# A change to a kernel

A Trainium2 kernel in raw Bass. Each change is traced through the code before it is run; then its result is given, and at the end why.

## The inputs

From the reference program:

~~~python
kernel_name = 'mk_macaron_d1_jaxref_r4_8cde1e'
~~~

The reference program's inputs, by name, type and shape:

~~~text
L0_attn_x: float32 [2, 2048, 256]
L0_attn_in_proj_w: float32 [1024, 256]
L0_attn_conv_w: float32 [512, 4]
L0_attn_conv_b: float32 [512]
L0_attn_x_proj_w: float32 [96, 512]
L0_attn_dt_proj_w: float32 [512, 64]
L0_attn_dt_proj_b: float32 [512]
L0_attn_A_log: float32 [512, 16]
L0_attn_D: float32 [512]
L0_attn_out_proj_w: float32 [256, 512]
L0_attn_c_fc_w: float32 [512, 256]
L0_attn_c_proj_w: float32 [256, 512]
L0_ffn_gate_w: float32 [8, 256]
L0_ffn_gate_b: float32 [8]
L0_ffn_W1: float32 [8, 256, 1024]
L0_ffn_b1: float32 [8, 1024]
L0_ffn_W2: float32 [8, 1024, 256]
L0_ffn_b2: float32 [8, 256]
~~~

## The kernel

This version passes the check below. Parts that the changes do not touch are left out, as marked.

~~~python
import math
import concourse.bass as bass
from concourse import mybir
from contextlib import ExitStack
FP32 = mybir.dt.float32
FP32R = mybir.dt.float32r
BF16 = mybir.dt.bfloat16
U32 = mybir.dt.uint32
ALU = mybir.AluOpType
ACT = mybir.ActivationFunctionType
AX = mybir.AxisListType
P = 128
TOKENS, D = 4096, 256
BATCH = 2
TT = TOKENS // P
DK = D // P
EXPERTS, FF, TOPK = 8, 1024, 2
CAP = 640
ROWS_E = TOPK * CAP
BLOCKS = EXPERTS * ROWS_E // P
# ... lines 21 to 31 left out
CT = 512
CTT = CT // P
MCH = TOKENS // CT
# ... lines 35 to 41 left out
C_CW, C_CB, C_DB, C_D, C_AL, C_ALL = 0, 4, 5, 6, 7, 7 + DS
def sem_maker(nc, C, tag):
    def get(name, own=False):
        full = f"{tag}_{name}" if own else f"{tag[0]}_{name}"
        if full not in C["sems"]:
            C["sems"][full] = C["whole"].enter_context(nc.semaphore(full))
        return C["sems"][full]
    return get
def buf_maker(nc, ctx, tag):
    return lambda name, shape, dt=FP32: ctx.enter_context(nc.sbuf_tensor(f"{tag}_{name}", shape, dt))
def chain(eng, sem, before=0):
# ... lines 53 to 58 left out
def choose(V, dve, link, C, B, ts, shifted, exp_ok, calls):
    n = ts.stop - ts.start
    bc = lambda a: a.unsqueeze(2).to_broadcast([P, n, EXPERTS])
    lg, pr, w1, red, oh, top = B["lg"][:, ts, :], B["pr"][:, ts, :], B["w1"][:, ts, :], B["red"][:, :, ts], B["oh"][:, :, ts, :], B["top"][:, :, ts]
# ... lines 63 to 78 left out
def route(nc, tag, X, C, PS, R, raw, W1, W2, xrows, sums, x_dram):
    ctx = ExitStack()
    with ctx:
        sem, sb = sem_maker(nc, C, tag), buf_maker(nc, ctx, tag)
        st = sb("stats", [P, TT, 6])
        small = sb("small", [P, 6, TT])
        mean, rstd, dif, mhalf = small[:, 0, :], small[:, 1, :], small[:, 2, :], small[:, 3, :]
        NX = 4
        xn = sb("xn", [P, NX, 4, D])
        xnT = sb("xnT", [P, 2, DK, 4 * P])
        lg = sb("lg", [P, TT, EXPERTS])
        pr = sb("pr", [P, TT, EXPERTS])
        w1 = sb("w1", [P, TT, EXPERTS])
        w2 = sb("w2", [P, TT, EXPERTS])
        red = sb("red", [P, 4, TT])
# ... lines 94 to 99 left out
        base = sb("base", [P, TOPK, EXPERTS])
# ... lines 101 to 115 left out
        inlow = sb("inlow", [P, NH, GT, TOPK, P], BF16)
        hot = sb("hot", [P, NH, TOPK, GT, BLOCKS])
        inblock = sb("inblock", [P, NH, TOPK, GT, 2, BLOCKS], BF16)
# ... lines 119 to 124 stand in the diff
        xn_ok, tp_ok, xnT_ok, lgp_ok, lg_ok = sem("xn_ok"), sem("tp_ok"), sem("xnT_ok"), sem("lgp_ok"), sem("lg_ok")
        sh_ok, ex_ok, ohb_ok, cum_ok = sem("sh_ok"), sem("ex_ok"), sem("ohb_ok"), sem("cum_ok")
        xn_out, xn_free = [sem(f"xn_out{g}") for g in range(NX)], sem("xn_free")
# ... lines 128 to 136 left out
        def _(sp):
            if x_dram is not None:
                for q in range(4):
                    sp.dma_start(X[:, q * Q:(q + 1) * Q, :],
                                 x_dram[q * Q * P:(q + 1) * Q * P, :].rearrange("(t p) d -> p t d", p=P)).then_inc(x_in[q], 16)
            def store(h):
                for g in range(NX):
                    sp.wait_ge(xn_ok, h * NX + (g + 1))
                    sp.dma_start(xrows[bass.ds(h * (NX * 4 * P) + g * 4 * P, 4 * P), 0:D].rearrange("(t p) d -> p t d", p=P),
                                 xn[:, g, :, :]).then_inc(xn_out[g], 16)
            if x_dram is not None:
                for h in range(HALVES):
                    for q in (2 * h, 2 * h + 1):
                        sp.wait_ge(x_in[q], 16)
                        sp.sem_inc(x_ready, 1)
                    if h > 0:
                        for g in range(NX):
                            sp.wait_ge(xn_out[g], h * 16)
                            sp.sem_inc(xn_free, 1)
                    store(h)
                for g in range(NX):
                    sp.wait_ge(xn_out[g], HALVES * 16)
            for q in range(4):
                load_quarter(sp, W1, W2, raw, 0, q).then_inc(sem_maker(nc, C, "e" + tag[1])(f"wraw{q}"), 16)
            for q in range(QUARTERS):
                sp.dma_start(sums[q * Q * P:(q + 1) * Q * P, :].rearrange("(t p) d -> p t d", p=P),
                             X[:, q * Q:(q + 1) * Q, :]).then_inc(based, 16)
            sp.wait_ge(w_ok, 1)
# ... lines 165 to 176 stand in the diff
            dve.sem_inc(xn_free, XN0)
            link(V.memset(red[:, 0, :], 0.0))
            def normed(out, t):
                return V.tensor_scalar(out, X[:, bass.ds(t, 1), :].rearrange("p o d -> p (o d)"),
                                       mean[:, bass.ds(t, 1)], rstd[:, bass.ds(t, 1)], ALU.subtract, ALU.mult)
# ... lines 182 to 215 left out
                link(V.tensor_tensor(lg[:, :, :], lg[:, :, :], C["gb"][:, :].unsqueeze(1).to_broadcast([P, TT, EXPERTS]), ALU.add))
# ... lines 217 to 231 left out
            V.tensor_copy(R["rows"][:, :], kept[:, 0, :])
# ... lines 233 to 274 left out
        def _(gp):
# ... lines 276 to 279 left out
            gp.wait_ge(counted, 1)
# ... lines 281 to 284 left out
            for q in range(QUARTERS if x_dram is not None else 0):
                gp.wait_ge(var_ok, q + 1)
                rs = rstd[:, bass.ds(q * Q, Q)]
                G.tensor_tensor(rs, rs, mhalf[:, 0:Q], ALU.pow).then_inc(rstd_ok, 1)
            gp.wait_ge(counted, 2)
            gp.wait_ge(place_ok, 1)
            for i in range(TT // (NH * GT)):
                for g in range(NH):
                    gp.wait_ge(hot_used, i * NH + (g + 1))
                    for c in range(TOPK):
                        t = bass.ds(i * (NH * GT) + g * GT, GT)
                        last = G.tensor_tensor(hot[:, g, c, :, :], count[:, 0:BLOCKS].unsqueeze(1).to_broadcast([P, GT, BLOCKS]),
                                               high[:, c, t].unsqueeze(2).to_broadcast([P, GT, BLOCKS]), ALU.subtract)
                    last.then_inc(apart_ok, 1)
        @block.scalar
        def _(act):
            if x_dram is not None:
                for h in range(HALVES):
                    for pair in range(0, NX, 2):
                        for g in range(2):
                            act.wait_ge(tp_ok, h * NX + (pair + g + 1 + TP0))
                            nc.scalar.activation(xnT[:, g, :, :], PS[:, 2 * g:2 * g + 2, :], ACT.Copy).then_inc(xnT_ok, 1)
                        for g in range(2):
                            act.wait_ge(lgp_ok, h * NX + (pair + g + 1))
                            nc.scalar.activation(lg[:, bass.ds(h * (NX * 4) + (pair + g) * 4, 4), :],
                                                 PS[:, 4 + g, 0:4 * EXPERTS].rearrange("p (t e) -> p t e", e=EXPERTS),
                                                 ACT.Copy).then_inc(lg_ok, 1)
                act.wait_ge(sh_ok, 1)
                nc.scalar.activation(lg[:, :, :], lg[:, :, :], ACT.Exp).then_inc(ex_ok, 1)
            for i in range(TT // (NH * GT)):
                for g in range(NH):
# ... lines 316 to 319 left out
                    nc.scalar.activation(one, one, ACT.Relu, scale=-1.0, bias=1.0).then_inc(abs_ok, 1)
                    act.wait_ge(abs_ok, i * (2 * NH) + (2 * g + 2))
                    nc.scalar.activation(inblock[:, g, :, :, 1, :].rearrange("p c a s -> p (c a) s"), one, ACT.Copy,
                                         scale=part_no[:, :]).then_inc(block_ok, 1)
        @block.tensor
# ... lines 325 to 330 stand in the diff
                        pe.wait_ge(xn_ok, h * NX + (pair + g + 1))
                        for k in range(DK):
                            for a in range(4):
                                last = nc.tensor.transpose(PS[:, 2 * g + k, a * P:(a + 1) * P],
                                                           xn[:, pair + g, a, k * P:(k + 1) * P], C["ident"][:, :])
                        last.then_inc(tp_ok, 1)
                    for g in range(2):
                        pe.wait_ge(xnT_ok, h * NX + (pair + g + 1))
                        pe.wait_ge(lg_ok, h * NX + (pair + g + 1))
# ... lines 340 to 369 left out
def experts(nc, tag, C, PS, R, raw, xrows, sums, W1, W2, b2):
    ctx = ExitStack()
    with ctx:
        sem, sb = sem_maker(nc, C, tag), buf_maker(nc, ctx, tag)
# ... lines 374 to 403 left out
        def chunks(eng, step):
# ... lines 405 to 483 left out
        def _(pe):
            M = nc.tensor.matmul
            pe.sem_inc(y_ok, Y0)
            def turn(i, c, first=False):
# ... lines 488 to 495 left out
            rows = [None]
# ... lines 497 to 522 left out
            def down_products(c, w):
                for t in range(CHT):
                    ts = slice(t * P, (t + 1) * P)
# ... lines 526 to 543 left out
        def _(act):
# ... lines 545 to 548 left out
            def rows(i, c):
                act.wait_ge(xT_ok, i * TURN + (c + 1))
                A(xh[:, c % 2, :, :].rearrange("p k c -> p (k c)"), PS[:, B_XT, :], ACT.Copy).then_inc(xh_ok, 1)
# ... lines 552 to 577 left out
        def _(dve):
# ... lines 579 to 584 left out
            def rows(i, c):
                dve.wait_ge(xh_ok, i * TURN + (c + 1))
                V.tensor_tensor(xl[:, c % 2, :, :].rearrange("p k c -> p (k c)"), PS[:, B_XT, :],
                                xh[:, c % 2, :, :].rearrange("p k c -> p (k c)").bitcast(FP32), ALU.subtract).then_inc(xl_ok, 1)
                if not (isinstance(i, int) and i == 0 and c == 0):
                    dve.wait_ge(picked, i * TURN + c)
                V.tensor_tensor(both_w[:, :, :], xin[:, c % CPE, :, D:D + TOPK],
                                R["pick"][:, bass.ds(i * (TURN * CHT) + c * CHT, CHT), :], ALU.mult).then_inc(part_w, 1)
                dve.wait_ge(part_w, i * TURN + (c + 1))
                V.tensor_tensor(wv[:, c % CPE, :], both_w[:, :, 0], both_w[:, :, 1], ALU.add).then_inc(picked, 1)
# ... lines 595 to 598 left out
            def bias_and_low(i, c):
                e2 = c // CPE
                def bias(pair):
# ... lines 602 to 646 left out
def mamba(nc, X, C, PS, sums, mamba_w, mamba_c, bc_dram, xrows):
    ctx = ExitStack()
    with ctx:
        sem, sb = sem_maker(nc, C, "m"), buf_maker(nc, ctx, "m")
# ... lines 651 to 661 left out
        mhalf = sb("mhalf", [P, 2, 2 * CTT])
# ... lines 663 to 670 left out
        xrT = sb("xrT", [P, DK, CT])
        hT = sb("hT", [P, DK, CT])
        XR = sb("XR", [P, CTT, D])
        XP = sb("XP", [P, CTT, D])
# ... lines 675 to 690 left out
        CALLS = [(0, 1), (1, 1)] + [(n, 2) for n in range(2, MCH, 2)]
# ... lines 692 to 701 left out
        yz_ok, xn_ok, sq_ok, v_ok, rs_ok, hr_ok, q_ok, xa_ok = (sem(n) for n in (
# ... lines 703 to 705 left out
        r_lg, r_pr, r_w1 = (by_tile(spare[a], EXPERTS) for a in range(3))
        r_st = by_tile(spare[3], 6)
        r_small = spare[0][:, TT * EXPERTS:TT * EXPERTS + 3 * TT].rearrange("p (n t) -> p n t", t=TT)
        r_mean, r_rstd, r_dif = (r_small[:, n, :] for n in range(3))
        r_red = spare[1][:, TT * EXPERTS:TT * EXPERTS + 3 * TT].rearrange("p (n t) -> p n t", t=TT)
        ROW_HOME = [(U, 0), (U, 1), (DTU, None), (DT, None)]
        def r_rows(c, t):
            home, par = ROW_HOME[c // 2]
            at = (c % 2) * 2 + t // 2
            both = home[:, at, :] if par is None else home[:, par, at, :]
# ... lines 716 to 727 stand in the diff
        STEPS = PAIRS * DS
        def on_pool(n, j):
            return j == 1 and n % 4 == 1
# ... lines 731 to 741 left out
        ON_PE, ON_ACT, ON_DVE, ON_POOL = range(4)
        _ = None
        LATE = {
# ... lines 745 to 748 left out
        EARLY = {
# ... lines 750 to 755 left out
        BACK = {
            ("g", 2): (1, 2, _, _), ("g", 3): (2, 3, _, _),
            ("out", 0): (4, 5, _, _), ("out", 1): (6, 7, _, _), ("sq", 0): (_, 8, _, _), ("v", 0): (_, _, _, 14),
            ("hr", 0): (_, 14, _, _), ("xa", 0): (_, _, _, 16), ("hT", 0): (15, 16, _, _), ("hT", 1): (16, 17, _, _), ("xa", 1): (_, _, _, 18),
            ("fc", 0): (20, 21, _, _), ("fc", 1): (23, 24, _, _), ("fc", 2): (24, 25, _, _), ("q", 0): (_, 25, _, _),
            ("fc", 3): (25, 26, _, _), ("q", 1): (_, 26, _, _), ("pj", 0): (27, 28, _, _), ("pj", 1): (28, 29, _, _),
        }
        RING = sorted((use for table in (LATE, EARLY, BACK) for use in table if table[use][ON_PE] is not None),
# ... lines 764 to 770 stand in the diff
            turn = k if use in LATE else k - 1 if use in EARLY else k + 1
            b = BANK[use]
            first, mid, last = (len(uses(t, b)) for t in ("first", "mid", "last"))
            if not isinstance(turn, int):
                return b, turn * mid + (first - mid) + uses("mid", b).index(use)
# ... lines 776 to 779 left out
        for n, (use, bank) in enumerate(
            [(("T", 0), 0), (("T", 1), 1), (("x", 0), 4), (("x", 1), 5), (("x", 2), 6), (("x", 3), 7),
             (("c", 0), 2), (("c", 1), 3), (("c", 2), 0), (("c", 3), 1), (("xp", 0), 4), (("dt", 0), 5), (("dt", 1), 0),
             (("z", 0), 2), (("z", 1), 3), (("z", 2), 6), (("z", 3), 7)]):
# ... lines 784 to 788 left out
        def bank(use, k, rows=P):
            return PS[0:rows, FIRST_BANK[use] if in_first(use, k) else BANK[use], :]
        def wait_written(eng, use, k):
            if in_first(use, k):
                eng.wait_ge(f_w, F_FIRST[use] + 1)
            else:
                b, n = so_far(use, k)
                eng.wait_ge(b_w[b], n + 1)
        def wait_read(eng, k, *wanted, into=None):
            if in_first(wanted[0], k):
                eng.wait_ge(f_r, max(F_FIRST[use] for use in wanted) + 1)
                return
            for b in range(2):
                of_bank = [use for use in wanted if BANK[use] == b]
                if of_bank and not (into and BANK[into] == b):
                    eng.wait_ge(b_r[b], so_far(max(of_bank, key=RING.index), k)[1] + 1)
        def written(use, k):
            return f_w if in_first(use, k) else b_w[BANK[use]]
        def read(use, k):
            return f_r if in_first(use, k) else b_r[BANK[use]]
        SEND_AT = 26
        def run(eng, turn, front, back, last_yz, between=lambda p: None):
            for p in FIRST:
                front(p, 0, 0)
            turn(0, 0, True, False)
            for k in range(1, MCH - 1):
                turn(k, k % 2, True, True)
            turn(MCH - 1, 1, False, True)
            last_yz()
# ... lines 818 to 830 stand in the diff
        def is_first(k):
            return isinstance(k, int) and k == 0
        def weights(at, width, tile, lo, n):
            return MW[:, at + tile * width + lo:at + tile * width + lo + n]
        @block.sync
        def _(sp):
            def load_sums(call):
                n, chunks = CALLS[call]
                sp.dma_start(X[:, n * CTT:(n + chunks) * CTT, :],
                             sums[n * CT:(n + chunks) * CT, :].rearrange("(t p) d -> p t d", p=P)).then_inc(landed[call], 16)
# ... lines 841 to 847 left out
            def load(k, p, s):
                n = p * DS + s
                for j, landed in ((0, b_in), (1, c_in)):
# ... lines 851 to 859 left out
                    sp.dma_start(BC[:, s % NBC, j, :], src.to_broadcast([P, CT])).then_inc(landed[s % NBC], 16)
            def send(k):
                wait_read(sp, k, ("xp", 0))
                sp.dma_start(bc_dram[bass.ds(k, 1), :, :, :].rearrange("o j s t -> (o j s) t"),
                             XD[DR:XPR, :]).then_inc(bc_out, 16)
            def front(p, k, par):
                if p == ("xp", 0):
                    send(k)
            def turn(k, par, has_front, has_back):
                sp.wait_ge(bc_out, k * 16 + 16)
                for p in range(PAIRS):
                    for s in range(DS):
                        load(k, p, s)
                        if p * DS + s == SEND_AT and has_front:
                            send(k + 1)
            run(sp, turn, front, lambda p, k, par: None, lambda: None)
            for c in range(MCH):
                sp.wait_ge(r_xn, c + 1)
                for h in range(2):
                    home, par = ROW_HOME[c // 2]
                    at = (c % 2) * 2 + h
# ... lines 881 to 887 stand in the diff
            pe.wait_ge(w_in, 16)
            def wait_free(use, k):
                if in_first(use, k):
                    same = [m for other, m in F_FIRST.items() if FIRST_BANK[other] == FIRST_BANK[use] and m < F_FIRST[use]]
                    if same:
                        pe.wait_ge(f_r, max(same) + 1)
                    return
                b, n = so_far(use, k)
                if isinstance(n, int) and n == 0:
                    pe.wait_ge(f_r, len(F_FIRST))
                else:
                    pe.wait_ge(b_r[b], n)
            def gated_turned(p, k):
                e = p[1]
                pe.wait_ge(yz_ok, k * 2 + (e // 2 + 1))
                for a in range(CTT):
                    last = nc.tensor.transpose(bank(p, k)[:, a * P:(a + 1) * P], YT[:, e % 2, a * P:(a + 1) * P], C["ident"][:, :])
                return last
            def front(p, k, par):
                kind, n = p
                if p not in RING:
                    return
                wait_free(p, k)
                if kind == "T":
                    pe.wait_ge(xr_ok, k + 1)
                    for t in range(CTT):
                        last = nc.tensor.transpose(bank(p, k)[:, t * P:(t + 1) * P], XR[:, t, n * P:(n + 1) * P], C["ident"][:, :])
                elif kind == "x":
                    wait_read(pe, k, ("T", 0), ("T", 1), into=p)
                    for d in range(DK):
                        last = M(bank(p, k), weights(W_IN, 2 * DI, d, n * P, P), xrT[:, d, :], start=(d == 0), stop=(d == DK - 1))
                elif kind == "z":
                    wait_read(pe, k, ("T", 0), ("T", 1), into=p)
                    for d in range(DK):
                        last = M(bank(p, k), xrT[:, d, n * P:(n + 1) * P], weights(W_IN, 2 * DI, d, DI, DI),
                                 start=(d == 0), stop=(d == DK - 1))
                elif kind == "g":
                    last = gated_turned(p, k)
                elif kind == "c":
                    pe.wait_ge(diag_ok, 1)
                    pe.wait_ge(tail_ok, k + 1)
                    wait_read(pe, k, ("x", n), into=p)
                    for t in range(DC):
                        last = M(bank(p, k), taps[:, n, t, :], XI[:, n, t:t + CT], start=(t == 0), stop=(t == DC - 1))
                elif kind == "xp":
                    pe.wait_ge(w_in2, 16)
                    pe.wait_ge(u_ok, k + 1)
                    for e in range(EK):
                        last = M(bank(p, k, XPR), weights(W_XP, XPR, e, 0, XPR), U[:, par, e, :], start=(e == 0), stop=(e == EK - 1))
                elif kind == "dt":
                    wait_read(pe, k, ("xp", 0), into=p)
                    last = M(bank(p, k), MW[0:DR, W_DT + n * P:W_DT + (n + 1) * P], XD[0:DR, :], start=True, stop=True)
                last.then_inc(written(p, k), 1)
            def back(p, k, par):
# ... lines 942 to 947 left out
                elif kind in ("out", "pj"):
                    at, src = (W_OUT, lambda e: T3[:, e:e + 1, :]) if kind == "out" else (W_PJ, hid)
                    if kind == "out":
                        wait_read(pe, k, ("g", 2), ("g", 3), into=p)
                        pe.wait_ge(xn_ok, k + 1)
                        rows = XP[:, 2 * n:2 * n + 2, :]
                    else:
                        pe.wait_ge(q_ok, k * 2 + 2)
                        pe.wait_ge(xa_ok, k * 2 + (n + 1 + XA0))
                        rows = X[:, bass.ds(k * CTT + 2 * n, 2), :]
# ... lines 958 to 962 left out
                elif kind == "hT":
                    pe.wait_ge(hr_ok, k + 1)
                    for t in range(CTT):
                        last = nc.tensor.transpose(bank(p, k)[:, t * P:(t + 1) * P], XR[:, t, n * P:(n + 1) * P], C["ident"][:, :])
                elif kind == "fc":
                    wait_read(pe, k, ("hT", 0), ("hT", 1), into=p)
# ... lines 969 to 979 stand in the diff
                                pe.wait_ge(f_r, len(F_FIRST))
                            else:
                                pe.wait_ge(yz_ok, k * 2 + p)
                            for j in range(2):
                                for a in range(CTT):
                                    ts = slice(a * P, (a + 1) * P)
                                    M(PS[:, B_Y + j, ts], U[:, par, 2 * p + j, ts], skip[:, 2 * p + j, :], start=(a == 0), stop=False)
                        for j in range(2):
                            wait_product(pe, k, n, j)
                            for a in range(CTT):
                                ts = slice(a * P, (a + 1) * P)
# ... lines 991 to 1034 stand in the diff
                return nc.scalar.activation(out, in_, func, **kw)
            def exp_set():
                act.preload_act_table_set("natural_log_exp_and_others")
            act.wait_ge(mc_in, 16)
            exp_set()
            F(A[:, :, :], mc[:, :, C_AL:C_AL + DS], ACT.Exp).then_inc(a_raw, 1)
            def row(k, t):
                return X[:, bass.ds(k * CTT + t, 1), :].rearrange("p o d -> p (o d)")
            def col(a, k, t):
                return a[:, bass.ds(k * CTT + t, 1)]
            def front(p, k, par):
# ... lines 1046 to 1060 left out
                elif kind == "c":
# ... lines 1062 to 1064 left out
                    F(U[:, par, n, :], bank(p, k), ACT.Silu if is_first(k) or n == EK - 1 else ACT.Identity,
                      bias=mc[:, n, C_CB:C_CB + 1]).then_inc(read(p, k), 1)
# ... lines 1067 to 1087 left out
                elif kind == "dt":
# ... lines 1089 to 1093 left out
                    bias = mc[:, n, C_DB:C_DB + 1]
# ... lines 1095 to 1106 left out
            def back(p, k, par):
# ... lines 1108 to 1135 left out
                elif kind == "q":
                    wait_read(act, k, ("fc", 2 * n), ("fc", 2 * n + 1))
                    F(hid(2 * n, 2), hid(2 * n, 2), ACT.Square).then_inc(q_ok, 1)
            def decay(k, p, s):
# ... lines 1140 to 1144 left out
                for j in range(2):
# ... lines 1146 to 1150 left out
                            wait_product(act, k, n - AHEAD, j)
                        act.wait_ge(kept, k * STEPS + (n - AHEAD + 1))
                    F(state(n, j), DT[:, e, :], ACT.Exp, scale=A[:, e, s:s + 1]).then_inc(dA_ok, 1)
# ... lines 1154 to 1159 stand in the diff
                        decay(k, 0, s)
                for p in range(PAIRS):
                    for s in range(DS):
                        n = p * DS + s
                        if n + AHEAD < STEPS:
                            decay(k, (n + AHEAD) // DS, (n + AHEAD) % DS)
                        elif has_front:
# ... lines 1167 to 1179 stand in the diff
            gp.sem_inc(xa_ok, XA0)
            def factors(call, n, chunks):
                sl = bass.ds(n * CTT, chunks * CTT)
                gp.wait_ge(var_ok, call + 1)
                G_.tensor_tensor(tk[:, 1:3, sl], tk[:, 1:3, sl], mhalf[:, :, 0:chunks * CTT], ALU.pow).then_inc(pow_ok, 1)
                gp.wait_ge(pow_ok, call * 3 + 1)
                G_.tensor_tensor(rrms[:, sl], rrms[:, sl], rstd[:, sl], ALU.mult).then_inc(pow_ok, 1)
                G_.tensor_tensor(shift[:, sl], nmean[:, sl], rstd[:, sl], ALU.mult).then_inc(pow_ok, 1)
                gp.wait_ge(pow_ok, call * 3 + 3)
                G_.tensor_tensor(rshift[:, sl], nmean[:, sl], rrms[:, sl], ALU.mult).then_inc(stat_ok, chunks)
            for call, (n, chunks) in enumerate(CALLS):
                factors(call, n, chunks)
            def front(p, k, par):
                kind, n = p
                es = slice(2 * n, 2 * n + 2)
                if kind == "add":
                    gp.wait_ge(sp_ln, k * 2 + (n + 1))
                    G_.tensor_tensor(DT[:, es, :], DT[:, es, :], sp1[:, :, :], ALU.add).then_inc(dt_ok, 1)
                elif kind == "du":
                    gp.wait_ge(u_ok, k + 1)
                    gp.wait_ge(dt_ok, k * 2 + (n + 1))
                    G_.tensor_tensor(DTU[:, es, :], DT[:, es, :], U[:, par, es, :], ALU.mult).then_inc(dtu_ok, 1)
            def back(p, k, par):
                kind, n = p
                if kind == "v":
                    gp.wait_ge(sq_ok, k + 1)
                    G_.tensor_tensor(ssq[:, :], ssq[:, :], eps[:, :], ALU.add).then_inc(v_ok, 1)
                    gp.wait_ge(v_ok, k + 1)
                    G_.tensor_tensor(ssq[:, :], ssq[:, :], mhalf[:, 0, 0:CTT], ALU.pow).then_inc(rs_ok, 1)
                elif kind == "xa":
                    wait_read(gp, k, ("out", n))
                    x = X[:, bass.ds(k * CTT + 2 * n, 2), :]
                    G_.tensor_tensor(x, x, XP[:, 2 * n:2 * n + 2, :], ALU.add).then_inc(xa_ok, 1)
            def power(n):
                ts = GROUPS[n]
                gp.wait_ge(r_var, n + 1)
                G_.tensor_tensor(r_rstd[:, ts], r_rstd[:, ts], mhalf[:, :, :].rearrange("p a b -> p (a b)")[:, 0:ts.stop - ts.start],
                                 ALU.pow).then_inc(r_pow, 1)
# ... lines 1218 to 1224 stand in the diff
                gp.wait_ge(c_in[n % NBC], k * (16 * STEPS // NBC) + 16 * (n // NBC + 1))
                if not (is_first(k) and n < NG):
                    gp.wait_ge(g_read, k * STEPS + (n - NG + 1))
                G_.tensor_tensor(G[:, n % NG, 1, :], HS[:, :], BC[:, n % NBC, 1, :], ALU.mult).then_inc(p_ok, 1)
            def turn(k, par, has_front, has_back):
                for p in range(PAIRS):
                    es = slice(2 * p, 2 * p + 2)
                    gp.wait_ge(dtu_ok, k * 2 + (p + 1))
                    for s in range(DS):
                        n = p * DS + s
                        gp.wait_ge(b_in[s % NBC], k * (16 * STEPS // NBC) + 16 * (n // NBC + 1))
                        if not (is_first(k) and n < 2):
                            gp.wait_ge(scanned, k * (2 * STEPS) + (2 * n - 2))
                        G_.tensor_tensor(dB[:, s % 2, :, :], DTU[:, es, :], BC[:, s % NBC, 0:1, :].to_broadcast([P, 2, CT]),
                                         ALU.mult).then_inc(dB_ok, 1)
                        if n >= 2 and on_pool(n - 2, 1):
                            weigh(k, n - 2)
# ... lines 1242 to 1247 stand in the diff
            link = chain(dve, dch)
            V.memset(mhalf[:, :, :], -0.5)
            V.memset(eps[:, :], RMS_EPS)
# ... lines 1251 to 1257 left out
            def tile(k, t, n=1):
                x = X[:, bass.ds(k * CTT + t, n), :]
                return x.rearrange("p o d -> p (o d)") if n == 1 else x
# ... lines 1261 to 1286 left out
                        V.tensor_scalar(taps[:, e, t, :], C["ident"][:, :], mc[:, e, C_CW + t:C_CW + t + 1], None, ALU.mult)
                    last = V.tensor_scalar(skip[:, e, :], C["ident"][:, :], mc[:, e, C_D:C_D + 1], None, ALU.mult)
# ... lines 1289 to 1305 left out
            def turn(k, par, has_front, has_back):
                for p in range(PAIRS):
                    for s in range(DS):
# ... lines 1309 to 1332 left out
                        V.tensor_tensor(ST[:, s, 2 * p:2 * p + last].bitcast(U32), PS[:, at:at + last, CT - 1].bitcast(U32),
                                        mask[:, bass.ds(k + 1, 1)].to_broadcast([P, last]), ALU.bitwise_and).then_inc(kept, 1)
# ... lines 1335 to 1339 left out
            R_LINKS = 6
            def row_statistics(n, ts):
                rlink = chain(dve, r_chain, n * R_LINKS)
                for t in range(ts.start, ts.stop):
                    if t == 6 * CTT:
                        wait_read(dve, 6, ("pj", 0), ("pj", 1))
                    elif t >= 7 * CTT and t % 2 == 0:
                        wait_read(dve, 7, ("pj", t // 2 % 2))
                    last = V.bn_stats(r_st[:, t, :], tile(t // CTT, t % CTT))
                rlink(last)
                m, rs, df, s = r_mean[:, ts], r_rstd[:, ts], r_dif[:, ts], r_st[:, ts, :]
# ... lines 1351 to 1409 stand in the diff
        keep = buf_maker(nc, ctx, "keep")
        X = keep("X", [P, TT, D])
        C = {
            "whole": ctx, "sems": {},
            "ident": keep("ident", [P, P]), "upper": keep("upper", [P, P], BF16), "onesb": keep("onesb", [P, P], BF16),
            "gate": keep("gate", [P, DK, EXPERTS]), "gb": keep("gb", [P, EXPERTS]), "rank": keep("rank", [P, EXPERTS]),
            "region": keep("region", [P, EXPERTS]), "b1": keep("b1", [P, EXPERTS * FK]),
            "oh": keep("oh", [P, TOPK, TT, EXPERTS]), "top": keep("top", [P, TOPK, TT]),
        }
        PS = ctx.enter_context(nc.psum_tensor("PS", [P, 8, 512], FP32))
        xrows = nc.dram_tensor("xrows", (TOKENS, D + TOPK), FP32, kind="Internal").ap()
        sums = nc.dram_tensor("sums", (TOKENS, D), FP32, kind="Internal").ap()
        setup(nc, C, gate, gate_b, b1)
        tokens_to_experts(nc, "0", X, C, PS, xrows, sums, w1, w2, b2, x)
        bc_dram = nc.dram_tensor("bc_rows", (MCH, 2, DS, CT), FP32, kind="Internal").ap()
# ... lines 1425 to 1427 left out
def tokens_to_experts(nc, n, X, C, PS, xrows, sums, w1, w2, b2, x_dram):
    ctx = ExitStack()
    with ctx:
        sb = buf_maker(nc, ctx, f"layer{n}")
        R = dict(token=sb("token", [P, BLOCKS], U32), dest=sb("dest", [P, BLOCKS], U32),
                 rows=sb("rows", [P, EXPERTS], U32), pick=sb("pick", [P, BLOCKS, TOPK]))
        raw = sb("raw", [P, 4, FF])
        route(nc, "r" + n, X, C, PS, R, raw, w1, w2, xrows, sums, x_dram)
        experts(nc, "e" + n, C, PS, R, raw, xrows, sums, w1, w2, b2)
def clear(nc, C, tags):
    numbers = sorted(h.num for name, h in C["sems"].items() if name.split("_")[0] in tags)
# ... lines 1439 to 1449 left out
        sem = sem_maker(nc, C, "s")
# ... lines 1451 to 1490 left out
        "gate": tiles(g("L0_ffn_gate_w").T),
# ... lines 1492 to 1512 left out
~~~

## The check

Each version is built for the chip and then run in the instruction-level simulator with its race detector on. The run must end, and the outputs must be finite and agree with the reference within bounds. A version can fail by a data race, a semaphore race, a deadlock, NaN or inf, wrong values, a read of memory that it has not written, or a refusal by the build. The simulator fills memory that was never written with NaN and refuses most reads of bytes that still belong to an earlier tile.

## Change 1, to the kernel above

~~~diff
--- before.py
+++ after.py
@@ -119,6 +119,8 @@
         tab = sb("tab", [P, 3, BLOCKS])
         zrow = sb("zrow", [P, 2 * BLOCKS], BF16)
         halves = sb("halves", [P, TT, TOPK])
+        ones = w1[:, 0:P // EXPERTS, :].rearrange("p t e -> p (t e)")
+        mean_set, mean_ok, centred = sem("mean_set"), sem("mean_ok"), sem("centred")
         x_in, x_ready, stat_ok = [sem(f"x_in{q}") for q in range(4)], sem("x_ready"), sem("stat_ok")
         zero_set, w_ok, w_out, based = sem("zero_set"), sem("w_ok"), sem("w_out"), sem("based")
         dch, var_ok, rstd_ok = sem("dch"), sem("var_ok"), sem("rstd_ok")
@@ -165,12 +167,19 @@
             sp.dma_start(xrows[:, D:D + TOPK].rearrange("(t p) c -> p t c", p=P), halves[:, :, :]).then_inc(w_out, 16)
             sp.wait_ge(based, 16 * QUARTERS)
             sp.wait_ge(w_out, 16)
+            if x_dram is None:
+                sp.wait_ge(sem_maker(nc, C, "m")("r_out"), MCH * 2 * 16)
         @block.vector
         def _(dve):
             V = nc.vector
             link = chain(dve, dch)
             V.memset(zrow[:, :], 0.0).then_inc(zero_set, 1)
             V.memset(mhalf, -0.5)
+            if x_dram is not None:
+                V.memset(ones[:, :], 1.0 / D).then_inc(mean_set, 1)
+                dve.wait_ge(mean_ok, 1)
+                V.tensor_tensor(C["gate"][:, :, :], C["gate"][:, :, :],
+                                PS[:, 6, 0:EXPERTS].unsqueeze(1).to_broadcast([P, DK, EXPERTS]), ALU.subtract).then_inc(centred, 1)
             V.memset(zcol[:, :], 1.0)
             V.memset(masks[:, 0, :], P - 1)
             V.memset(masks[:, 1, :], TOKENS - 1)
@@ -325,6 +334,12 @@
         def _(pe):
             pe.sem_inc(tp_ok, TP0)
             pe.sem_inc(lg_ok, LG0)
+            if x_dram is not None:
+                pe.wait_ge(mean_set, 1)
+                for k in range(DK):
+                    last = nc.tensor.matmul(PS[:, 6, 0:EXPERTS], ones[:, :], C["gate"][:, k, :], start=(k == 0), stop=(k == DK - 1))
+                last.then_inc(mean_ok, 1)
+                pe.wait_ge(centred, 1)
             for h in range(HALVES if x_dram is not None else 0):
                 for pair in range(0, NX, 2):
                     for g in range(2):
@@ -716,12 +731,17 @@
             return both[:, (t % 2) * D:(t % 2 + 1) * D]
         def r_turned(c):
             return xrT[:, :, :] if c % 2 == 0 else XI[:, 0:DK, 0:CT]
-        r_chain, r_var, r_pow, r_xn, r_T, r_xT, r_l, r_lg_ok = (sem(n) for n in (
-            "r_chain", "r_var", "r_pow", "r_xn", "r_T", "r_xT", "r_l", "r_lg_ok"))
+        ROWS_AT = {
+            ("T", 0): (0, 0), ("T", 1): (0, 1), ("x", 0): (0, None), ("x", 1): (1, 0), ("c", 0): (1, 1), ("x", 2): (1, None),
+            ("c", 1): (2, 0), ("x", 3): (2, 1), ("c", 3): (2, None), ("c", 2): (3, 0), ("z", 0): (3, 1), ("xp", 0): (3, None),
+            ("dt", 0): (4, 0), ("dt", 1): (4, 1), ("z", 1): (4, None), ("z", 2): (5, 0), ("z", 3): (5, 1),
+        }
+        r_chain, r_var, r_pow, r_xn, r_T, r_xT, r_l = (sem(n) for n in (
+            "r_chain", "r_var", "r_pow", "r_xn", "r_T", "r_xT", "r_l"))
         r_shift, r_exp, r_out, r_dch = (sem(n) for n in ("r_shift", "r_exp", "r_out", "r_dch"))
-        R_T, R_L = (2, 4), (6, 7)
+        R_T, R_L = {6: 2, 7: 4}, {5: 6, 6: 7, 7: 2}
         GROUPS = [slice(0, 4 * CTT), slice(4 * CTT, 7 * CTT), slice(7 * CTT, TT)]
-        CHOSEN = [slice(0, 4 * CTT), slice(4 * CTT, TT)]
+        CHOSEN = [slice(0, 7 * CTT), slice(7 * CTT, TT)]
         block = ctx.enter_context(nc.Block())
         B_H, B_Y, AHEAD = 2, 6, 2
         PAIRS = EK // 2
@@ -764,7 +784,7 @@
                       key=lambda use: [table[use][ON_PE] for table in (LATE, EARLY, BACK) if use in table][0])
         BANK = {use: n % 2 for n, use in enumerate(RING)}
         def uses(turn, bank):
-            late, early, back = turn not in ("end",), turn in ("first", "mid"), turn in ("mid", "last", "end")
+            late, early, back = turn not in ("end",), turn not in ("end",), turn in ("mid", "last", "end")
             return [use for use in RING if BANK[use] == bank and (
                 (late and use in LATE) or (early and use in EARLY) or (back and use in BACK))]
         def so_far(use, k):
@@ -818,13 +838,16 @@
             for p in BACK:
                 between(p)
                 back(p, MCH - 1, 1)
-        def items(engine, n, k, par, has_front, has_back, front, back):
+        def items(engine, n, k, par, has_front, has_back, front, back, rows=lambda p: None):
             for p in LATE:
                 if LATE[p][engine] == n:
                     front(p, k, par)
             for p in EARLY:
-                if EARLY[p][engine] == n and has_front:
-                    front(p, k + 1, 1 - par)
+                if EARLY[p][engine] == n:
+                    if has_front:
+                        front(p, k + 1, 1 - par)
+                    else:
+                        rows(p)
             for p in BACK:
                 if BACK[p][engine] == n and has_back:
                     back(p, k - 1, 1 - par)
@@ -881,7 +904,6 @@
                     both = home[:, at, :] if par is None else home[:, par, at, :]
                     sp.dma_start(xrows[c * CT + h * 2 * P:c * CT + (h + 1) * 2 * P, 0:D].rearrange("(t p) d -> p t d", p=P),
                                  both.rearrange("p (t d) -> p t d", d=D)).then_inc(r_out, 16)
-            sp.wait_ge(r_out, MCH * 2 * 16)
         @block.tensor
         def _(pe):
             M = nc.tensor.matmul
@@ -969,11 +991,43 @@
                     for d in range(DK):
                         last = M(bank(p, k), weights(W_FC, 2 * D, d, n * P, P), hT[:, d, :], start=(d == 0), stop=(d == DK - 1))
                 last.then_inc(written(p, k), 1)
+            def rows_turned(c, d, into):
+                wait_read(pe, c, ("pj", 0), ("pj", 1))
+                for t in range(CTT):
+                    last = nc.tensor.transpose(into[:, t * P:(t + 1) * P], X[:, c * CTT + t, d * P:(d + 1) * P], C["ident"][:, :])
+                return last
+            def logits(c, into):
+                for t in range(CTT):
+                    for d in range(DK):
+                        last = M(into[:, t * EXPERTS:(t + 1) * EXPERTS], r_turned(c)[:, d, t * P:(t + 1) * P], C["gate"][:, d, :],
+                                 start=(d == 0), stop=(d == DK - 1))
+                return last
+            def rows(p):
+                if p not in ROWS_AT:
+                    return
+                c, d = ROWS_AT[p]
+                wait_free(p, MCH)
+                if d is None:
+                    wait_read(pe, MCH, *[q for q in ROWS_AT if ROWS_AT[q] in ((c, 0), (c, 1))])
+                    last = logits(c, bank(p, MCH))
+                else:
+                    last = rows_turned(c, d, bank(p, MCH))
+                last.then_inc(written(p, MCH), 1)
+            def between(p):
+                if p == ("g", 2):
+                    for d in range(DK):
+                        last = rows_turned(6, d, PS[:, R_T[6] + d, :])
+                    last.then_inc(r_T, 1)
+                elif p == ("hT", 0):
+                    wait_read(pe, MCH, ("z", 2), ("z", 3))
+                    logits(5, PS[:, R_L[5], :]).then_inc(r_l, 1)
+                    pe.wait_ge(r_xT, 1)
+                    logits(6, PS[:, R_L[6], :]).then_inc(r_l, 1)
             def turn(k, par, has_front, has_back):
                 for p in range(PAIRS):
                     for s in range(DS):
                         n = p * DS + s
-                        items(ON_PE, n, k, par, has_front, has_back, front, back)
+                        items(ON_PE, n, k, par, has_front, has_back, front, back, rows)
                         if s == 0:
                             pe.wait_ge(u_ok, k + 1)
                             if is_first(k) and p == 0:
@@ -991,44 +1045,23 @@
                                 last = M(PS[:, B_Y + j, ts], G[:, n % NG, j, ts], C["ident"][:, :], is_transpose=True,
                                          start=False, stop=(s == DS - 1 and a == CTT - 1))
                         last.then_inc(g_read, 1)
-            def rows_turned(c):
-                pe.wait_ge(r_xn, c + 1)
-                if c >= 2:
-                    pe.wait_ge(r_xT, c - 1)
+            run(pe, turn, front, back, lambda: None, between)
+            for h in range(2):
+                wait_read(pe, MCH - 1, ("pj", h))
+                if h == 0:
+                    pe.wait_ge(r_l, 2)
                 for d in range(DK):
-                    for t in range(CTT):
-                        last = nc.tensor.transpose(PS[:, R_T[c % 2] + d, t * P:(t + 1) * P], r_rows(c, t)[:, d * P:(d + 1) * P], C["ident"][:, :])
+                    for t in range(2):
+                        last = nc.tensor.transpose(PS[:, R_T[7] + h, (2 * d + t) * P:(2 * d + t + 1) * P],
+                                                   X[:, 7 * CTT + 2 * h + t, d * P:(d + 1) * P], C["ident"][:, :])
                 last.then_inc(r_T, 1)
-            def logits(c):
-                pe.wait_ge(r_xT, c + 1)
-                if c >= 2:
-                    pe.wait_ge(r_lg_ok, c - 1)
-                for t in range(CTT):
+            for h in range(2):
+                pe.wait_ge(r_xT, h + 2)
+                for t in range(2):
                     for d in range(DK):
-                        last = M(PS[:, R_L[c % 2], t * EXPERTS:(t + 1) * EXPERTS], r_turned(c)[:, d, t * P:(t + 1) * P], C["gate"][:, d, :],
-                                 start=(d == 0), stop=(d == DK - 1))
-                last.then_inc(r_l, 1)
-            def between(p):
-                if p == ("hT", 0):
-                    rows_turned(0)
-                    rows_turned(1)
-                    logits(0)
-                    rows_turned(2)
-                    logits(1)
-                    logits(2)
-                elif p == ("fc", 0):
-                    rows_turned(3)
-                elif p == ("pj", 0):
-                    logits(3)
-            run(pe, turn, front, back, lambda: None, between)
-            rows_turned(4)
-            rows_turned(5)
-            logits(4)
-            rows_turned(6)
-            logits(5)
-            logits(6)
-            rows_turned(7)
-            logits(7)
+                        last = M(PS[:, R_L[7], (2 * h + t) * EXPERTS:(2 * h + t + 1) * EXPERTS],
+                                 xrT[:, h, (2 * d + t) * P:(2 * d + t + 1) * P], C["gate"][:, d, :], start=(d == 0), stop=(d == DK - 1))
+            last.then_inc(r_l, 1)
         @block.scalar
         def _(act):
             def F(out, in_, func, **kw):
@@ -1154,6 +1187,17 @@
             def keep(k, p, s):
                 n = p * DS + s
                 F(ST[:, s, 2 * p + 1:2 * p + 2], HS[:, CT - 1:CT], ACT.Copy, scale=fmask[:, bass.ds(k + 1, 1)]).then_inc(p_kept, 1)
+            def rows(p):
+                if p not in ROWS_AT:
+                    return
+                c, d = ROWS_AT[p]
+                wait_written(act, p, MCH)
+                if d is None:
+                    act.wait_ge(yz_ok, 2 * (MCH - 1))
+                    F(r_lg[:, c * CTT:(c + 1) * CTT, :], bank(p, MCH)[:, 0:CTT * EXPERTS].rearrange("p (t e) -> p t e", e=EXPERTS),
+                      ACT.Copy).then_inc(read(p, MCH), 1)
+                else:
+                    F(r_turned(c)[:, d, :], bank(p, MCH), ACT.Copy).then_inc(read(p, MCH), 1)
             def turn(k, par, has_front, has_back):
                 if is_first(k):
                     for s in range(AHEAD):
@@ -1167,13 +1211,25 @@
                             decay(k + 1, 0, n + AHEAD - STEPS)
                         if on_pool(n, 1):
                             keep(k, p, s)
-                        items(ON_ACT, n, k, par, has_front, has_back, front, back)
+                        items(ON_ACT, n, k, par, has_front, has_back, front, back, rows)
                         if n == LATE["sz", 0][ON_ACT] and not has_front:
                             exp_set()
-            run(act, turn, front, back, lambda: None)
-            for n, ts in enumerate(CHOSEN):
+            def exponentials(n):
                 act.wait_ge(r_shift, n + 1)
-                F(r_lg[:, ts, :], r_lg[:, ts, :], ACT.Exp).then_inc(r_exp, 1)
+                F(r_lg[:, CHOSEN[n], :], r_lg[:, CHOSEN[n], :], ACT.Exp).then_inc(r_exp, 1)
+            def between(p):
+                if p == ("fc", 0):
+                    exponentials(0)
+            run(act, turn, front, back, lambda: None, between)
+            for h in range(2):
+                act.wait_ge(r_T, h + 2)
+                F(xrT[:, h, :], PS[:, R_T[7] + h, :], ACT.Copy).then_inc(r_xT, 1)
+            act.wait_ge(r_pow, 4)
+            for a in range(CTT):
+                t = 7 * CTT + a
+                last = F(r_rows(7, a), row(7, a), ACT.Identity, scale=r_rstd[:, t:t + 1], bias=r_dif[:, t:t + 1])
+            last.then_inc(r_xn, 1)
+            exponentials(1)
         @block.gpsimd
         def _(gp):
             G_ = nc.gpsimd
@@ -1218,7 +1274,6 @@
             def between(p):
                 if p == ("v", 0):
                     power(0)
-                elif p == ("xa", 1):
                     power(1)
             def weigh(k, n):
                 gp.wait_ge(scanned, k * (2 * STEPS) + (2 * n + 2))
@@ -1242,6 +1297,8 @@
                         items(ON_POOL, n, k, par, has_front, has_back, front, back)
             run(gp, turn, front, back, lambda: None, between)
             power(2)
+            gp.wait_ge(r_pow, 3)
+            G_.tensor_tensor(r_dif[:, GROUPS[2]], r_mean[:, GROUPS[2]], r_rstd[:, GROUPS[2]], ALU.mult).then_inc(r_pow, 1)
         @block.vector
         def _(dve):
             V = nc.vector
@@ -1351,59 +1408,53 @@
                 V.tensor_tensor(m, s[:, :, 1], s[:, :, 4], ALU.add)
                 V.tensor_tensor(df, s[:, :, 1], s[:, :, 4], ALU.subtract)
                 rlink(V.tensor_tensor(rs, s[:, :, 2], s[:, :, 5], ALU.add))
-                rlink(V.tensor_scalar(m, m, 0.5, None, ALU.mult))
+                rlink(V.tensor_scalar(m, m, -0.5, None, ALU.mult))
                 rlink(V.tensor_tensor(df, df, df, ALU.mult))
                 rlink(V.tensor_scalar(df, df, 0.25, LN_EPS, ALU.mult, ALU.add))
                 rlink(V.scalar_tensor_tensor(rs, rs, 1.0 / D, df, ALU.mult, ALU.add))
                 dve.sem_inc(r_var, 1)
             def normal_rows(c):
-                dve.wait_ge(r_pow, 1 if c < 4 else 2 if c < 7 else 3)
+                dve.wait_ge(r_pow, 1 if c < 4 else 2)
                 for a in range(CTT):
                     t = c * CTT + a
-                    last = V.tensor_scalar(r_rows(c, a), tile(c, a), r_mean[:, t:t + 1], r_rstd[:, t:t + 1], ALU.subtract, ALU.mult)
+                    last = V.tensor_scalar(r_rows(c, a), tile(c, a), r_mean[:, t:t + 1], r_rstd[:, t:t + 1], ALU.add, ALU.mult)
                 last.then_inc(r_xn, 1)
-            def turned(c):
-                dve.wait_ge(r_T, c + 1)
-                if c >= 2:
-                    dve.wait_ge(r_l, c - 1)
-                V.tensor_copy(r_turned(c), PS[:, R_T[c % 2]:R_T[c % 2] + DK, :]).then_inc(r_xT, 1)
-            def take_logits(c):
-                dve.wait_ge(r_l, c + 1)
-                V.tensor_tensor(r_lg[:, c * CTT:(c + 1) * CTT, :], PS[:, R_L[c % 2], 0:CTT * EXPERTS].rearrange("p (t e) -> p t e", e=EXPERTS),
-                                C["gb"][:, :].unsqueeze(1).to_broadcast([P, CTT, EXPERTS]), ALU.add).then_inc(r_lg_ok, 1)
+            def scaled(out, raw, ts):
+                return V.tensor_tensor(out, raw, r_rstd[:, ts].unsqueeze(2).to_broadcast([P, ts.stop - ts.start, EXPERTS]), ALU.mult)
+            def offset(ts):
+                return V.tensor_tensor(r_lg[:, ts, :], r_lg[:, ts, :],
+                                       C["gb"][:, :].unsqueeze(1).to_broadcast([P, ts.stop - ts.start, EXPERTS]), ALU.add)
+            def fresh_logits(c):
+                return PS[:, R_L[c], 0:CTT * EXPERTS].rearrange("p (t e) -> p t e", e=EXPERTS)
             rlink = chain(dve, r_dch)
             kinds = dict(lg=r_lg, pr=r_pr, w1=r_w1, red=r_red, oh=C["oh"], top=C["top"])
-            def chosen(n, chunks):
-                dve.wait_ge(r_lg_ok, chunks)
+            def chosen(n):
                 choose(V, dve, rlink, C, kinds, CHOSEN[n], r_shift, r_exp, n + 1)
+            dve.wait_ge(r_T, 1)
+            V.tensor_copy(r_turned(6), PS[:, R_T[6]:R_T[6] + DK, :]).then_inc(r_xT, 1)
             row_statistics(0, GROUPS[0])
             row_statistics(1, GROUPS[1])
-            for c in range(3):
+            for c in range(4):
                 normal_rows(c)
-            turned(0)
-            normal_rows(3)
-            turned(1)
-            take_logits(0)
-            turned(2)
-            take_logits(1)
-            normal_rows(4)
-            take_logits(2)
-            turned(3)
-            normal_rows(5)
-            normal_rows(6)
-            take_logits(3)
-            chosen(0, 4)
+            dve.wait_ge(r_pow, 2)
+            wait_read(dve, MCH, ("z", 1))
+            old = slice(0, 5 * CTT)
+            scaled(r_lg[:, old, :], r_lg[:, old, :], old)
+            dve.wait_ge(r_l, 2)
+            for c in (5, 6):
+                ts = slice(c * CTT, (c + 1) * CTT)
+                last = scaled(r_lg[:, ts, :], fresh_logits(c), ts)
+            rlink(last)
+            rlink(offset(CHOSEN[0]))
+            chosen(0)
+            for c in range(4, 7):
+                normal_rows(c)
             row_statistics(2, GROUPS[2])
-            turned(4)
-            turned(5)
-            normal_rows(7)
-            take_logits(4)
-            turned(6)
-            take_logits(5)
-            take_logits(6)
-            turned(7)
-            take_logits(7)
-            chosen(1, 8)
+            dve.wait_ge(r_pow, 3)
+            dve.wait_ge(r_l, 3)
+            rlink(scaled(r_lg[:, GROUPS[2], :], fresh_logits(7), GROUPS[2]))
+            rlink(offset(GROUPS[2]))
+            chosen(1)
 def build(nc, x, gate, gate_b, b1, b2, w1, w2, mamba_w, mamba_c, out):
     ctx = ExitStack()
     with ctx:
~~~

### Trace

1. Hunks in order.
 - `route`: `ones` views 16 tiles of `w1` (128 columns). New semaphores are `mean_set`, `mean_ok`, `centred`.
 - `route` SP: layer 1 ends with a wait on `m_r_out` for 8*2*16 = 256.
 - `route` DVE and PE: the mean of `C["gate"]` goes through PSUM bank 6 and is subtracted from the gate.
 - `mamba` tables: `ROWS_AT` is added, `R_T`, `R_L` and `CHOSEN` change, and `uses` counts EARLY in the last turn.
 - `items` gains `rows`.
 - `mamba` SP: the closing `r_out` wait is removed.
 - PE: raw X is transposed and multiplied in turn 7 and in `between`.
 - ACT: copies into `xrT`, `XI` and `r_lg`, writes row 7, and takes exponentials.
 - Pool: both early powers run at `("v", 0)`, and `r_dif` becomes a bias.
 - DVE: negated mean, scaled logits, new order.

2. Gate centring. `ones` is [128,128] of 1/256, so two accumulating matmuls leave the mean over all 256 features on every partition. Bank 6 uses 8 columns, start at k=0. PE waits `mean_set`, DVE waits `mean_ok`, and PE waits `centred` before any logits. `w1` is overwritten later by DVE, which has already waited for `mean_ok`. DVE takes one PSUM input. This place is ordered.

3. Algebra. x·(g − mean g) equals (x − mean x)·g, and multiplying by rstd then adding `gb` gives the old logits. Layer 0 feeds normalised rows, whose mean is about zero, so centring does not alter them. `r_mean` is now −mean; `normal_rows` uses ADD then MULT. Row 7 uses scale rstd and bias `r_dif` = −mean·rstd. The signs agree.

4. Ring counts. For k = 8 an EARLY use has turn 7. `ROWS_AT` has 17 entries, and the `F_FIRST` list also has 2+4+4+1+2+4 = 17. Each PE call increments `written(p, MCH)` and each ACT call increments `read(p, MCH)`, matching the enlarged `uses("last")`. The ACT columns of EARLY and part of `so_far` are left out, so only this agreement is established.

5. Buffers of the first trips. T0 and T1 fill `xrT` for chunk 0, and x0 multiplies it after `wait_read`. x1 and c0 fill `XI` for chunk 1. c1 starts chunk 2 in `xrT`; ACT waits for c1 to be written, which PE does after the x0 matmuls, and matmuls complete in program order. The last ring use, z3, fills `XI` for chunk 5 after z1 filled the logits of chunk 4. Its product waits for z2 and z3. No overwrite before use appears.

6. Could bank 2 or 3 collide at `between(("g", 2))`? PE has already waited for the products of the last steps. With AHEAD 2 and STEPS 32 (PAIRS 2 and DS 16, as the passing counts imply), step 30's state would sit in banks 2 and 3 and step 31's in 4 and 5. The exact place of the DVE read that increments `kept` is left out. If it precedes the product of step 31, as strict FIFO issue would suggest, it is covered. This remains open but does not decide the verdict.

7. Banks 6 and 7 at `("hT", 0)`: the turned g2 and g3 came earlier and waited for `yz_ok`, so the Y banks had been read. Chunk 6 enters `xrT` by a DVE copy after `r_T` 1. Chunk 7 goes through banks 4 and 5, then `xrT` after `r_T` 2 and 3, and PE waits `r_xT` 2 and 3. Its logits go to bank 2, which DVE had already emptied when `r_xT` reached 1.

8. Is there a cycle? PE at hT0 needs `r_xT` 1; DVE gives it at once after `r_T` 1. Pool at v0 needs `r_var` 1 and 2; DVE computes these without waiting for the end of ACT's list, since chunk 6's pj reads fell in turn 7. `chosen(0)` needs `r_l` 2 from hT0 and `r_exp` 1 from ACT at fc0. ACT at fc0 needs `r_shift` 1, which DVE produces before it waits for `r_exp`. Group 2 comes afterwards. The waits drain.

9. Shared semaphores. `r_pow` rises 1, 2, 3 by powers and 4 by the bias product; Pool waits for 3 before that. `r_xn` has seven DVE increments and one from ACT; ACT waits `r_pow` 4, reached only through `r_var` 3, after DVE's linked statistics behind `normal_rows(6)`. `r_xT` 1 is awaited by PE before ACT's two. Neither count can be filled early.

10. The removed wait. The block previously ended with `sp.wait_ge(r_out, MCH * 2 * 16)`. That wait protected two things: the rows of `xrows` in DRAM, and the SBUF sources `U`, `DTU`, `DT`. The new wait in `route` comes after `based` and `w_out`, at the end of layer 1's SP list. It protects the gathers in `experts`, and the weight store writes only columns D onward.

11. What protects the sources? `mamba` opens its own `ExitStack`, so its buffers are released at its end. Layer 1 then allocates over the same space. DVE starts with `V.memset(zrow[:, :], 0.0)` and the masks, and Pool and ACT fill `hot` and `inblock`. None of the printed lines makes these engines wait for `m_r_out`. A barrier between engines would not cover these SP stores, which nothing waits for before it; the Trainium skill's DMA page says only the full completion increment shows a transfer has landed.

12. Do the bytes coincide? The homes hold `U` 2*4*512*4 = 16 KiB, `DTU` 8 KiB and `DT` 8 KiB, 32 KiB in all. In layer 1 the likely idle buffers are `xn` at 16 KiB and `xnT` at 8 KiB, 24 KiB together. The homes cannot all fit there. They escape only if the remainder lies above all that layer 1's `route` writes, or in other gaps. The offsets in `mamba` are partly left out, so the overlap is probable, not proved.

13. The clear between phases is also left out. If it included tag `m`, the late wait would never be met; nothing printed says it does.

14. Ranking. The arithmetic, rings and handshakes hold on the printed lines. The first expected fault is a layer 1 write to SBUF that an unfinished store of normalised rows still reads, because the `r_out` wait moved to the end of `route`. A pass would need disjoint placement. The forecast is a data race, with real doubt from the hidden addresses.

Verdict before the run: it fails with a data race (chance of passing: 45 in 100).

### Result

The version failed with a data race.

~~~text
RaceCondition: Single-core race (core 0)
WRITE(r1_count_i) without proper synchronization with prior op READ(m_U) that updates m_r_out to 96, but this WRITE only waited on m_r_out >= 0. The prior op is SDMA packets on HWDGE queue of SP (qSPDynamicHW) engines 0,1,2,3,4,5,6,7,8,9,10,11,12,13,14,15 (#586 on engine 0).
Prior Instruction I-9721 :  SP DMACopy out=[dt.float32@xrows_set+330240:[[258, 128], [33024, 2], [1, 256]]] in=[dt.float32@m_U_set+2560:[[4096, 128], [256, 2], [1, 256]]] queue=qSPDynamicHW mode=Copy oob_is_err=True cce_op=AluOpType.bypass single_packet=False ant_dge_precooked=True  update:S[m_r_out]+=16
Current Instruction I-22087 :  PL Iota out=[dt.int32@r1_count_i_set:[[128, 128], [1, 128]]] pattern=[[1, 128]] base=0 channel_multiplier=0 
~~~

## Trying a fix

Steps 10, 11 and 14 found it: the 96 on `m_r_out` is the sixth store, c = 2 and h = 1, reading `m_U` at 2048 + 512 = 2560, and layer 1's Iota writes `r1_count_i` there. The full wait must end `mamba`'s SP list, before any buffer is reused.

~~~diff
--- before.py
+++ after.py
@@ -168,6 +168,4 @@
             sp.wait_ge(based, 16 * QUARTERS)
             sp.wait_ge(w_out, 16)
-            if x_dram is None:
-                sp.wait_ge(sem_maker(nc, C, "m")("r_out"), MCH * 2 * 16)
         @block.vector
         def _(dve):
@@ -905,4 +903,5 @@
                     sp.dma_start(xrows[c * CT + h * 2 * P:c * CT + (h + 1) * 2 * P, 0:D].rearrange("(t p) d -> p t d", p=P),
                                  both.rearrange("p (t d) -> p t d", d=D)).then_inc(r_out, 16)
+            sp.wait_ge(r_out, MCH * 2 * 16)
         @block.tensor
         def _(pe):
~~~

The 8 * 2 stores give 256, so SP leaves `mamba` only after every source has been read, and the block's end holds layer 1 back as in the passing kernel. The late wait becomes redundant and goes. No store waits on a later block, so no cycle appears. The rest of the change keeps its new order. What remains is a fault after the reported Iota or wrong values from the centred gate, which the first message could have hidden. Chance of passing: 88 in 100.

The patched version passed the check.

The patch cures the fault: all stores have landed before `mamba` ends. The run confirms that order and shows no second fault; the patched version was not run on a chip. It gives up the overlap of these stores with layer 1's `route`, and keeps the centred gate, the turn 7 work and the new rings. The pass without the late wait shows that it is not needed once `mamba` waits for 256; step 13's clear is not settled.

## Why change 1 failed

The deciding rule is in the Trainium skill's DMA page: only the full completion increment shows that a transfer is over. In the passing kernel SP waited for 256 before `mamba`'s block ended and its `ExitStack` released the homes. A chip has no such order in the failing version either, so an overwritten row could reach `xrows`; not run.

The trace in hindsight. The forecast was right, by the true cause. Steps 10 and 11 decided it, and the message confirms for Pool that layer 1 does not wait for `m_r_out`. Step 12 called the overlap "probable, not proved", since the placement is left out; the message settles it for `m_U` under `r1_count_i`, a buffer in left-out lines, rather than under the `hot` or `inblock` that step 11 listed. Steps 4, 6 and 13 also lean on left-out lines. The patched version ran through with the rings of step 4 and the bank use of step 6 as the change has them, and the check found no fault there; it no longer has the late wait of step 13, so the hidden clear stays open.

To carry over. When the wait for a DMA's completion moves past the end of the phase that owns an SBUF buffer which the DMA reads or writes, check every engine and every DMA of the next phase that may write the released bytes, not only the consumer of the DMA's destination.
